# A change to a kernel

A Trainium2 kernel in raw Bass. Each change is traced through the code before it is run; then its result is given, and at the end why.

## The inputs

From the reference program:

~~~python
kernel_name = 'mk_xattn_ffn_d1_seqx_r8_42ee46'
~~~

The reference program's inputs, by name, type and shape:

~~~text
x: float32 [16, 100, 256]
ctx_2048: float32 [16, 1444, 256]
L0_xattn_Wq: float32 [256, 256]
L0_xattn_bq: float32 [256]
L0_xattn_Wkv: float32 [256, 512]
L0_xattn_bkv: float32 [512]
L0_xattn_Wp: float32 [256, 256]
L0_xattn_bp: float32 [256]
L0_ffn_Wr: float32 [256, 8]
L0_ffn_br: float32 [8]
L0_ffn_W1: float32 [256, 1024]
L0_ffn_b1: float32 [1024]
L0_ffn_W2: float32 [1024, 256]
L0_ffn_b2: float32 [256]
L0_ffn_A1: float32 [8, 16, 256]
L0_ffn_B1: float32 [8, 1024, 16]
L0_ffn_A2: float32 [8, 16, 1024]
L0_ffn_B2: float32 [8, 256, 16]
~~~

## The kernel

This version passes the check below. Parts that the changes do not touch are left out, as marked.

~~~python
from contextlib import ExitStack
import concourse.bass as bass
import numpy as np
from concourse import mybir
F32 = mybir.dt.float32
BF16 = mybir.dt.bfloat16
F16 = mybir.dt.float16
ALU = mybir.AluOpType
ACT = mybir.ActivationFunctionType
AX = mybir.AxisListType
RMAX = bass.bass_isa.ReduceOp.max
ds = bass.ds
P = 128
BATCH, SEQ, D = 16, 100, 256
H, HD = 16, 16
NQ = BATCH * SEQ
NK = 16 * 1444
E, R, FF = 8, 16, 1024
DC = D // P
FC = FF // P
LORA_SCALE = 2.0
EPS = 1e-5
QMAX = 127.0
PMAX = 255.0
SMIN = 1e-8
RNE = 12582912.0
INT_STEP = 2.0 ** -24
QT_TILES = 13
NQP = QT_TILES * P
XTILES = 16
TPS = 4
STEP = TPS * P
Q_STEPS = XTILES // TPS
K_STEPS = NK // STEP
STEPS = Q_STEPS + K_STEPS + 1
RING = 3
LOOP_AT = Q_STEPS + 1
LOOP_N = (STEPS - 1 - RING - LOOP_AT) // RING
BODIES = 12
CHUNKS = 2 * BODIES
CSTEP = 962
CSIZE = NK - (CHUNKS - 1) * CSTEP
CHALF = CSIZE // 2
JOBS = 2 * QT_TILES
BLOCKS, BODY_C = 4, 3
QB = NQ // BLOCKS
GROUPS, GT = 15, 4
BTILES = GROUPS * GT
TILES = BODY_C * BTILES + 1
LASTK = NK - P
DUP = BODY_C * BTILES * P - LASTK
YR = 5
LAG_SUM, LAG_PV = 1, 2
S2_RING = 3
SINGLE = (2, 6, 10, 14)
JOBS_AT = [1 if s in SINGLE else 2 for s in range(GROUPS)]
REGION = BTILES * P
REGIONS = [(0, REGION), (REGION, REGION), (2 * REGION, NK - 2 * REGION)]
KROWS = ((0, 0), (16, 0), (32, 0), (48, 1), (64, 1), (80, 2))
QROWS = ((0, 0), (16, 1), (32, 2), (48, 0), (64, 1), (80, 0))
NROW = 6 * HD
MROW = NROW + 3
SROWS = (0, 16, 32, 64, 80, 96)
HALVES = ((0, 48), (64, 112))
QS_PARTS = ((0, 7), (7, QT_TILES))
VCH = 20
VPARTS = GROUPS // 5
SLOTS_BLOCK = BODY_C * JOBS + 2
SLOTS_HEAD = BLOCKS * SLOTS_BLOCK + 2
assert sum(JOBS_AT) == JOBS and CSIZE % 2 == 0 and DUP == 64
assert Q_STEPS + 1 + RING * LOOP_N <= STEPS - 2
EPI_SLOT = 6
ITEMS = FC * E
BATCH_I = 8
AR, CR = 4, 16
R_STEPS = 8 + 2 * 9 + 1
class Step:
    def __init__(self, first, i=None):
        self.first, self.i = first, i
        self.n = first if i is None else first + RING * i
        self.r = first % RING
    def uses(self, since):
        u = (self.first - since) // RING + 1
        return u if self.i is None else u + self.i
    def __add__(self, k):
        return Step(self.first + k, self.i)
def prep_slots(eng, slot):
    for k in range(-1, LOOP_AT):
        slot(Step(k))
    with eng.Fori(0, LOOP_N) as i:
        for s in range(RING):
            slot(Step(LOOP_AT + s, i))
    for k in range(LOOP_AT + RING * LOOP_N, STEPS + 1):
        slot(Step(k))
def has(k, first=0):
    return k.i is not None or first <= k.first < STEPS
def build(nc, x, ctx, Wq, bq, Wkv, bkv, Wp, bp, Wr, br, W1, b1, W2, b2, A1, B1, A2, B2, out):
    stack = ExitStack()
    with stack:
        def sem(name):
            return stack.enter_context(nc.semaphore(name))
        def dram(name, shape, dt):
            return nc.dram_tensor(name, shape, dt, kind="Internal").ap()
        def tensors(st):
            return lambda name, shape, dt: st.enter_context(nc.sbuf_tensor(name, shape, dt))
# ... lines 106 to 112 left out
        psum = stack.enter_context(nc.psum_tensor("psum", [P, 8, 512], F32))
        sb = tensors(stack)
# ... lines 115 to 126 left out
        O = sb("O", [SEQ, BLOCKS * H + 1, BLOCKS, HD], F32)
# ... lines 128 to 145 left out
        with ExitStack() as st:
            sb = tensors(st)
            K3 = sb("K3", [P, 2, NK], BF16)
            QT = sb("QT", [P, 3, NQP], BF16)
            QS = sb("QS", [P, NQP], BF16)
# ... lines 151 to 154 left out
            mT = sb("mT", [3 * QT_TILES, P], BF16)
            vwin = sb("vwin", [P, VPARTS, VCH, HD], F16)
            vxw = sb("vxw", [P, HD], F16)
            acc_s = sb("acc_s", [P, QB], F32)
            rsum = sb("rsum", [SEQ, BLOCKS], F32)
            with ExitStack() as st2:
                sb = tensors(st2)
                y = sb("y", [P, YR, GT, QB], F32)
                yx = sb("yx", [P, QB], F32)
                xh = sb("xh", [P, YR, GT, QB], F16)
                xhx = sb("xhx", [P, QB], F16)
            with ExitStack() as st2:
                sb = tensors(st2)
                vin = sb("vin", [P, VCH, D], F32)
                vo = sb("vo", [P, H, VCH, HD], F16)
                vinx = sb("vinx", [P, D], F32)
                vox = sb("vox", [P, H, HD], F16)
        with ExitStack() as st:
            sb = tensors(st)
            x1 = sb("x1", [SEQ, BATCH, D], F32)
            wp = sb("wp", [P, DC, D], F32)
            bp_r = sb("bp_r", [SEQ, D], F32)
            st2n = sb("st2n", [SEQ, 3, BATCH], F32)
            hT = sb("hT", [P, DC, NQ], F32)
            wr = sb("wr", [P, DC, E], F32)
            br_r = sb("br_r", [SEQ, E], F32)
            lg = sb("lg", [SEQ, 4, BATCH, E], F32)
            lgs = sb("lgs", [SEQ, 2, BATCH], F32)
            iota_e = sb("iota_e", [SEQ, E], F32)
            combT = sb("combT", [E, NQ], F32)
            combS = sb("combS", [E, QB], F32)
            sel_e = sb("sel_e", [E, E, P], F32)
            combB = sb("combB", [P, E, QB], F32)
            w1 = sb("w1", [P, DC, FF], F32)
            w2 = sb("w2", [P, FC, D], F32)
            b1c = sb("b1c", [P, FC], F32)
            b2_r = sb("b2_r", [E, D], F32)
            a1T = sb("a1T", [P, DC, P], F32)
            b1T = sb("b1T", [R * E, FF], F32)
            a2T = sb("a2T", [P, FC, P], F32)
            b2x = sb("b2x", [P, 2, D], F32)
            mask_d = sb("mask_d", [P, E], F32)
            t1d = sb("t1d", [P, E, QB], F32)
            mix = sb("mix", [P, FC, QB], F32)
            t2s = sb("t2s", [P, 2, QB], F32)
            res = sb("res", [SEQ, BLOCKS, D], F32)
            iota_i = sb("iota_i", [SEQ, E], mybir.dt.int32)
            with ExitStack() as st2:
                sb = tensors(st2)
                attn = sb("attn", [SEQ, BATCH, D], F32)
                sq2 = sb("sq2", [SEQ, BATCH, D], F32)
                oT = sb("oT", [P, DC, QB], F32)
                a1 = sb("a1", [P, D], F32)
                a2 = sb("a2", [P, FF], F32)
                b1n = sb("b1n", [P, FC, E, R], F32)
                b2n = sb("b2n", [P, DC, 2, 4, 32], F32)
            with ExitStack() as st2:
                sb = tensors(st2)
                act_a = sb("act_a", [P, AR, QB], F32)
                act_c = sb("act_c", [P, CR, QB], F32)
        pool_passed, sp_passed, pe_passed = sem("pool_passed"), sem("sp_passed"), sem("pe_passed")
        weights_in, x_in, ident_ready, zeroed = sem("weights_in"), sem("x_in"), sem("ident_ready"), sem("zeroed")
# ... lines 217 to 232 left out
        k1_in, qs_in = [sem(f"k1_in{j}") for j in range(2)], [sem(f"qs_in{j}") for j in range(2)]
        k_in = [sem(f"k_in{r}") for r in range(3)]
        q_in, m_in = sem("q_in"), sem("m_in")
        v_in = [sem(f"v_in{q}") for q in range(VPARTS)]
        vxw_in = sem("vxw_in")
        main_init, ones_ready, ring_init = sem("main_init"), sem("ones_ready"), sem("ring_init")
        s1_ready, s1_free = sem("s1_ready"), sem("s1_free")
        m_step, m3_ready, mt_copied = sem("m_step"), sem("m3_ready"), sem("mt_copied")
        s2_ready, exp_done = sem("s2_ready"), sem("exp_done")
        summed, summed_x = sem("summed"), sem("summed_x")
        rounded_y, rounded_yx = sem("rounded_y"), sem("rounded_yx")
        table_ready = sem("table_ready")
        pv_done, pv_done_x = sem("pv_done"), sem("pv_done_x")
        evicted, rsum_done = sem("evicted"), sem("rsum_done")
        fw_in, x1_in, out_stored = sem("fw_in"), sem("x1_in"), sem("out_stored")
        b2n_zero, f_const, f_zero = sem("b2n_zero"), sem("f_const"), sem("f_zero")
        w_turned, w_ready, attn_ready = sem("w_turned"), sem("w_ready"), sem("attn_ready")
        o_turned, oT_ready, o_proj, x1_ready = sem("o_turned"), sem("oT_ready"), sem("o_proj"), sem("x1_ready")
        ln2_step, ln2_root, h_turned, hT_ready = sem("ln2_step"), sem("ln2_root"), sem("h_turned"), sem("hT_ready")
        logits, r_step, r_exp, comb_ready = sem("logits"), sem("r_step"), sem("r_exp"), sem("comb_ready")
        comb_turned, combT_ready, comb_spread = sem("comb_turned"), sem("combT_ready"), sem("comb_spread")
# ... lines 254 to 256 left out
        def wait_prep_stores(eng):
            for r in range(RING):
                last = Step(STEPS - 1 - (STEPS - 1 - r) % RING)
                eng.wait_ge(k_stored[r], 48 * last.uses(r))
                eng.wait_ge(v_stored[r], 16 * last.uses(Q_STEPS + (r - Q_STEPS) % RING))
        def kv_psum(j):
            return psum[:, 2 + j, :]
        ct_psum, kt_psum = psum[:, 0:2, :], psum[:, 6:8, :]
        def qi_psum(c):
            return psum[:, 2 * c:2 * c + 2, :].rearrange("p a n -> p (a n)").bitcast(BF16)
        def s1_buf(n):
            return psum[:, 2 * (n % 2):2 * (n % 2) + 2, :]
        def s2_bank(j):
            return psum[:, 4 + j % S2_RING, 0:QB]
        ACC = psum[:, 7, 0:QB]
        def block_of(h, b):
            return BLOCKS * h + b
        def groups_before(h, b, c):
            return BODY_C * GROUPS * block_of(h, b) + GROUPS * c
        def tiles_before(h, b, c):
            return TILES * block_of(h, b) + 1 + BTILES * c
        def body_of(h, b, c):
            return BODIES * h + BODY_C * b + c
        PRO_SLOTS = BODIES * JOBS + 2
        def s1_at(h, b, c, pass1):
            if pass1:
                return PRO_SLOTS + SLOTS_HEAD * h + SLOTS_BLOCK * b + JOBS * c
            return PRO_SLOTS + SLOTS_HEAD * (H - 1) + 2 * b
        def bodies(eng, body, head_start=lambda h, pass1: None):
            with eng.Fori(0, H - 1) as h:
                head_start(h, True)
                with eng.Fori(0, BLOCKS) as b:
                    body(h, b, 0, True)
                    with eng.Fori(1, BODY_C) as c:
                        body(h, b, c, True, later=True)
                body(h, None, None, True)
            head_start(H - 1, False)
            with eng.Fori(0, BLOCKS) as b:
                body(H - 1, b, 0, False)
                with eng.Fori(1, BODY_C) as c:
                    body(H - 1, b, c, False, later=True)
        FW = 16 * (10 + E + E * DC)
        T2 = psum[:, 4:6, 0:QB]
        def item(i):
            pair, e, f2 = i // (2 * E), i % (2 * E) // 2, i % 2
            return 2 * pair + f2, e, 2 * (pair % 2) + f2
        def pool_after(pool):
            pool.wait_ge(s1_free, 2 + s1_at(H - 1, BLOCKS, 0, False) + 2)
            pool.memset(b2n[:], 0.0).then_inc(b2n_zero, 1)
            pool.iota(iota_i[:], pattern=[[1, E]], base=0, channel_multiplier=0).then_inc(f_const, 1)
            pool.memset(sel_e[:], 0.0).then_inc(f_zero, 1)
            pool.memset(mask_d[:], 0.0).then_inc(f_zero, 1)
            pool.wait_ge(f_zero, 2)
            pool.affine_select(out=sel_e[:], in_=sel_e[:], compare_op=ALU.not_equal, fill=1.0, base=0,
                               pattern=[[-1, E], [0, P]], channel_multiplier=1).then_inc(f_const, 1)
            seen = 2
            for step, value in ((0, 1.0), (1, -1.0)):
                for r in range(R):
                    m = mask_d[:, step:E]
                    pool.affine_select(out=m, in_=m, compare_op=ALU.not_equal, fill=value, base=-r,
                                       pattern=[[-R, E - step]], channel_multiplier=1).then_inc(f_zero, 1)
                    seen += 1
                    pool.wait_ge(f_zero, seen)
            pool.sem_inc(f_const, 1)
            with pool.Fori(0, BLOCKS) as b:
                for i in range(ITEMS):
                    f, e, _ = item(i)
                    pool.wait_ge(c_made, AR + ITEMS * b + i + 1)
                    if e == 0:
                        if i < 2:
                            pool.wait_ge(block_done, b)
                        pool.sem_inc(pool_passed, 1)
                        pool.tensor_scalar(mix[:, f, :], act_c[:, i % CR, :], 1.0, 0.0, ALU.mult, ALU.add)\
                            .then_inc(mixed, 1)
                    else:
                        pool.wait_ge(mixed, CR + ITEMS * b + i - 1)
                        pool.tensor_tensor(mix[:, f, :], mix[:, f, :], act_c[:, i % CR, :], ALU.add).then_inc(mixed, 1)
        def act_after(act):
# ... lines 335 to 351 left out
            act.activation(combT[:].rearrange("p (b n) -> p b n", b=BLOCKS), psum[0:E, 0:4, 0:QB], ACT.Copy)\
                .then_inc(combT_ready, 1)
            with act.Fori(0, BLOCKS) as b:
                for e in range(E):
                    act.wait_ge(comb_spread, E * b + e + 1)
# ... lines 357 to 359 left out
                for i in range(ITEMS):
                    f, e, bank = item(i)
                    act.wait_ge(p_ready, ITEMS * b + i + 1)
                    act.wait_ge(c_made, ITEMS * b + i + 1)
                    act.activation(act_a[:, i % AR, :], psum[:, bank, 0:QB], ACT.Gelu_apprx_tanh, bias=b1c[:, f:f + 1])\
                        .then_inc(a_ready, 1)
                act.wait_ge(t2_done_c, CR // BATCH_I + (ITEMS // BATCH_I) * (b + 1))
                act.wait_ge(block_done, b)
                act.activation(t2s[:], T2, ACT.Copy).then_inc(t2_copied, 1)
        def dve_after(dve):
            dve.wait_ge(x1_in, 16)
            dve.wait_ge(fw_in, FW)
            rows = O[:, 1:, :, :].rearrange("p (h b) s d -> p (b s) h d", h=H)
            for hh in range(H):
                last = dve.tensor_tensor(attn[:, :, hh * HD:(hh + 1) * HD], rows[:, :, hh, :],
                                         vscale[0:SEQ, hh * HD:(hh + 1) * HD].unsqueeze(1).to_broadcast([SEQ, BATCH, HD]),
                                         ALU.mult)
            last.then_inc(attn_ready, 1)
            dve.tensor_tensor(x1[:], x1[:], bp_r[:].unsqueeze(1).to_broadcast([SEQ, BATCH, D]), ALU.add)\
                .then_inc(ln2_step, 1)
            dve.wait_ge(ln2_step, 1)
# ... lines 381 to 385 left out
            for b in range(BLOCKS):
                dve.wait_ge(o_proj, b + 1)
                at = 2 * (b % 2)
                dve.tensor_tensor(x1[:, BLOCKS * b:BLOCKS * (b + 1), :], psum[0:SEQ, at:at + 2, :].rearrange("p a (s n) -> p (a s) n", n=D),
                                  x1[:, BLOCKS * b:BLOCKS * (b + 1), :], ALU.add).then_inc(x1_ready, 1)
            dve.wait_ge(x1_ready, BLOCKS)
            dve.tensor_reduce(st2n[:, 0, :], x1[:], AX.X, ALU.add).then_inc(ln2_step, 1)
            dve.wait_ge(ln2_step, 2)
            dve.tensor_scalar(st2n[:, 1, :], st2n[:, 0, :], 1.0 / D, None, ALU.mult).then_inc(ln2_step, 1)
# ... lines 395 to 409 left out
            def then(ins):
                nonlocal n
                n += 1
                ins.then_inc(r_step, 1)
                dve.wait_ge(r_step, n)
            def per_row(v):
                return v.unsqueeze(2).to_broadcast([SEQ, BATCH, E])
            p, q, s0 = lg[:, 1, :, :], lg[:, 0, :, :], lgs[:, 0, :]
            iota_b = iota_e[:].unsqueeze(1).to_broadcast([SEQ, BATCH, E])
            dve.wait_ge(logits, 1)
            dve.wait_ge(f_const, 3)
            then(dve.tensor_tensor(lg[:, 0, :, :], psum[0:SEQ, 4, 0:BATCH * E].rearrange("p (t e) -> p t e", e=E),
                                   br_r[:].unsqueeze(1).to_broadcast([SEQ, BATCH, E]), ALU.add))
# ... lines 423 to 445 left out
            with dve.Fori(0, BLOCKS) as b:
# ... lines 447 to 449 left out
                for e in range(E):
                    last = dve.tensor_scalar(t1d[:, e, :], psum[:, 6, 0:QB], mask_d[:, e:e + 1], None, ALU.mult)
                last.then_inc(t1d_ready, 1)
                for i in range(ITEMS):
# ... lines 454 to 461 left out
                        .then_inc(c_made, 1)
                dve.wait_ge(rows_ready, b + 1)
                dve.wait_ge(out_stored, 16 * b)
                dve.tensor_tensor(res[:], psum[0:SEQ, 6:8, :].rearrange("p a (s n) -> p (a s) n", n=D),
                                  x1[:, ds(BLOCKS * b, BLOCKS), :], ALU.add).then_inc(block_done, 1)
        def pe_after(pe):
            pe.wait_ge(fw_in, FW)
            pe.wait_ge(s1_free, 2 + s1_at(H - 1, BLOCKS, 0, False) + 2)
            for c in range(DC):
                last = pe.transpose(psum[:, 0, c * P:(c + 1) * P], a1[:, c * P:(c + 1) * P], identf[:])
            last.then_inc(w_turned, 1)
            for c in range(FC):
                last = pe.transpose(psum[:, 1 + c // 4, c % 4 * P:(c % 4 + 1) * P], b1n[:, c, :, :].rearrange("p e r -> p (e r)"), identf[:])
            last.then_inc(w_turned, 1)
            for c in range(FC):
                last = pe.transpose(psum[:, 3 + c // 4, c % 4 * P:(c % 4 + 1) * P], a2[:, c * P:(c + 1) * P], identf[:])
            last.then_inc(w_turned, 1)
            for half in range(2):
                for c in range(DC):
                    last = pe.transpose(psum[:, 5, (half * DC + c) * P:(half * DC + c + 1) * P],
                                        b2n[:, c, half, :, :].rearrange("p g r -> p (g r)"), identf[:])
            last.then_inc(w_turned, 1)
            pe.wait_ge(attn_ready, 1)
# ... lines 485 to 527 left out
            def t2_batch(b, k):
                pe.wait_ge(c_made, AR + ITEMS * b + BATCH_I * (k + 1))
                if k == 0:
                    pe.wait_ge(t2_copied, b)
                for f2 in range(2):
                    for g in range(4):
                        i = BATCH_I * k + 2 * g + f2
                        f, e, _ = item(i)
                        last = pe.matmul(psum[32 * g:32 * g + R, 4 + e // 4, 0:QB], a2T[:, f, e * R:(e + 1) * R],
                                         act_c[:, i % CR, :], start=(f == 0), stop=(f == FC - 1), skip_group_check=True)
                last.then_inc(t2_done_c, 1)
# ... lines 539 to 580 left out
        def _(sp):
            sp.dma_start(wkv[:], Wkv.rearrange("(c p) n -> p c n", p=P)).then_inc(weights_in, 16)
            sp.dma_start(wq[:], Wq.rearrange("(c p) n -> p c n", p=P)).then_inc(weights_in, 16)
            sp.dma_start(bkv_r[:], bkv.partition_broadcast(P)).then_inc(weights_in, 16)
            sp.dma_start(bq_r[:], bq.partition_broadcast(P)).then_inc(weights_in, 16)
            full = NQ // P
            sp.dma_start(xn[:, 0:full, :], x_rows[0:full * P, :].rearrange("(t p) d -> p t d", p=P)).then_inc(x_in, 16)
            sp.dma_start(xn[0:NQ - full * P, full, :], x_rows[full * P:NQ, :]).then_inc(x_in, 16)
            def key_row(k):
                if k.i is None and k.first == STEPS - 1:
                    return NK - STEP
                return (k.n - Q_STEPS) * STEP
            def load(k):
                if not has(k, Q_STEPS):
                    return
                if k.i is not None or k.first >= Q_STEPS + RING:
                    sp.wait_ge(src_turned, k.n - RING + 1)
                sp.dma_start(src[:, k.r, :, :], ctx_rows[ds(key_row(k), STEP), :].rearrange("(t p) d -> p t d", p=P))\
                    .then_inc(src_in[k.r], 16)
            def store_v(k):
                if not has(k, Q_STEPS):
                    return
                sp.wait_ge(biased, TPS * (k.n + 1))
                if k.i is None and k.first == STEPS - 1:
                    sp.dma_start(v32_d[(TILES - 1) * P:TILES * P, :], kv[:, k.r, TPS - 1, D:2 * D])\
                        .then_inc(v_stored[k.r], 16)
                else:
                    sp.dma_start(v32_d[ds(key_row(k), STEP), :].rearrange("(t p) d -> p t d", p=P),
                                 kv[:, k.r, :, D:2 * D]).then_inc(v_stored[k.r], 16)
# ... lines 610 to 625 left out
            def slot(k):
                load(k + RING)
                store_v(k)
                store_k(k + -1)
# ... lines 630 to 635 left out
            sp.wait_ge(v_max, STEPS - Q_STEPS)
            def load_region(head, parity, r):
                at, size = REGIONS[r]
                for row, i in KROWS:
                    sp.dma_start(K3[row:row + HD, parity, at:at + size],
                                 kT_d[i, ds(head * HD, HD), at:at + size]).then_inc(k_in[r], 16)
            def load_q(head, ring):
                for row, i in QROWS:
                    sp.dma_start(QT[row:row + HD, ring, :], qT_d[i, ds(head * HD, HD), 0:NQP]).then_inc(q_in, 16)
            def load_qs(head, piece):
                first, end = QS_PARTS[piece]
                for row in SROWS:
                    sp.dma_start(QS[row:row + HD, first * P:end * P], qi_d[ds(head * HD, HD), first * P:end * P])\
                        .then_inc(qs_in[piece], 16)
            def load_k1(head, cp, j):
                for k, (top, end) in enumerate(HALVES):
                    keys = ds((2 * cp + j) * CSTEP + k * CHALF, CHALF)
                    sp.dma_start(K1[top:end, j, 0:CHALF], kT_d[:, ds(head * HD, HD), keys]).then_inc(k1_in[j], 16)
            def after_job(slot):
                sp.wait_ge(s1_ready, slot + 1)
            for piece in range(2):
                load_qs(0, piece)
            for j in range(2):
                load_k1(0, 0, j)
            load_q(0, 0)
            for r in range(3):
                load_region(0, 0, r)
            sp.wait_ge(q_in, 96)
            load_q(1, 1)
            for r in range(3):
                sp.wait_ge(k_in[r], 96)
                load_region(1, 1, r)
            with sp.Fori(0, 9) as c:
                sp.wait_ge(vo_ready, c)
                sp.dma_start(vin[:], v32_d[ds(c * VCH * P, VCH * P), :].rearrange("(t p) d -> p t d", p=P))\
                    .then_inc(vin_in, 16)
                after_job(JOBS * c + QT_TILES - 1)
                load_k1(0, c + 1, 0)
                after_job(JOBS * c + JOBS - 1)
                load_k1(0, c + 1, 1)
                sp.wait_ge(vo_ready, c + 1)
                sp.dma_start(v_d.rearrange("(h c) p n -> c p h n", c=9)[ds(c, 1), :, :, :].rearrange("c p h n -> (c p) h n"),
                             vo[:].rearrange("p h t d -> p h (t d)")).then_inc(vo_stored, 16)
            sp.dma_start(vinx[:], v32_d[(TILES - 1) * P:TILES * P, :]).then_inc(vx_in, 16)
            sp.wait_ge(vx_zero, 1)
            sp.dma_start(vx_d.rearrange("h p d -> p h d"), vox[:]).then_inc(vx_stored, 16)
            for c in range(9, BODIES):
                after_job(JOBS * c + QT_TILES - 1)
                load_k1((c + 1) // BODIES, (c + 1) % BODIES, 0)
                if c == BODIES - 1:
                    after_job(JOBS * c + QT_TILES + QS_PARTS[0][1] - 1)
                    load_qs(1, 0)
                after_job(JOBS * c + JOBS - 1)
                load_k1((c + 1) // BODIES, (c + 1) % BODIES, 1)
                if c == BODIES - 1:
                    load_qs(1, 1)
            sp.wait_ge(vx_stored, 16)
            sp.wait_ge(vo_stored, 16 * 9)
            for q in range(VPARTS):
                sp.dma_start(vwin[:, q, :, :].rearrange("p t d -> p (t d)"), v_d[q, :, :]).then_inc(v_in[q], 16)
            sp.dma_start(vxw[:], vx_d[0, :, :]).then_inc(vxw_in, 16)
            def next_values(h, b, c, last, head_end):
                carry = 0 if last else (BODY_C * b + c + 1) // BODIES
                base = s1_at(h, b, c, True) + 2
                nxt = BODY_C * b + c + 1
                head = h + 1 + nxt // BODIES
                for q in range(VPARTS):
                    if not last and q == 0:
                        after_job(base + QT_TILES - 1)
                        load_k1(head % H, nxt % BODIES, 0)
                    if not last and q == 1 and head_end:
                        after_job(base + QT_TILES + QS_PARTS[0][1] - 1)
                        load_qs((h + 2) % H, 0)
                    if not last and q == 2:
                        after_job(base + JOBS - 1)
                        load_k1(head % H, nxt % BODIES, 1)
                        if head_end:
                            load_qs((h + 2) % H, 1)
                    sp.wait_ge(pv_done, YR + groups_before(h, b, c) + 5 * (q + 1))
                    sp.dma_start(vwin[:, q, :, :].rearrange("p t d -> p (t d)"),
                                 v_d[ds((h + carry) * 9 + 3 * ((c + 1) % BODY_C) + q, 1), :, :]
                                 .rearrange("a p n -> (a p) n")).then_inc(v_in[q], 16)
            def blocks(h, b, last, refill):
                head = (h if last else h + (b + 1) // BLOCKS)
                for c in range(BODY_C):
                    next_values(h, b, c, last, refill and c == BODY_C - 1)
                    if c == 0:
                        sp.wait_ge(pv_done_x, block_of(h, b) + 1)
                        sp.dma_start(vxw[:], vx_d[ds(head, 1), :, :].rearrange("a p n -> (a p) n"))\
                            .then_inc(vxw_in, 16)
                    if refill:
                        nxt = (h + 2) % H
                        load_region(nxt, h % 2, c)
            with sp.Fori(0, H - 1) as h:
                sp.wait_ge(q_in, 96 * (h + 2))
                load_q((h + 2) % H, (h + 2) % 3)
                with sp.Fori(0, BLOCKS - 1) as b:
                    blocks(h, b, False, False)
                blocks(h, BLOCKS - 1, False, True)
            with sp.Fori(0, BLOCKS) as b:
                blocks(H - 1, b, True, False)
            for j in range(2):
                sp.wait_ge(k1_in[j], 32 * (BODIES * H + 1))
            for piece in range(2):
                sp.wait_ge(qs_in[piece], 96 * (H + 1))
            sp.wait_ge(s1_free, 2 + s1_at(H - 1, BLOCKS, 0, False) + 2)
            sp.dma_start(x1[:], x.rearrange("b s d -> s b d")).then_inc(x1_in, 16)
            sp.dma_start(wp[:], Wp.rearrange("(c p) n -> p c n", p=P)).then_inc(fw_in, 16)
            sp.dma_start(bp_r[:], bp.partition_broadcast(SEQ)).then_inc(fw_in, 16)
            sp.dma_start(wr[:], Wr.rearrange("(c p) n -> p c n", p=P)).then_inc(fw_in, 16)
            sp.dma_start(br_r[:], br.partition_broadcast(SEQ)).then_inc(fw_in, 16)
            sp.dma_start(w1[:], W1.rearrange("(c p) n -> p c n", p=P)).then_inc(fw_in, 16)
            sp.dma_start(w2[:], W2.rearrange("(c p) n -> p c n", p=P)).then_inc(fw_in, 16)
            sp.dma_start(b1c[:], b1.rearrange("(c p) -> p c", p=P), allow_slow_non_contiguous=True).then_inc(fw_in, 16)
            sp.dma_start(b2_r[:], b2.partition_broadcast(E)).then_inc(fw_in, 16)
            sp.dma_start(a1[:], A1.rearrange("e r d -> (e r) d")).then_inc(fw_in, 16)
            sp.dma_start(a2[:], A2.rearrange("e r f -> (e r) f")).then_inc(fw_in, 16)
            sp.wait_ge(b2n_zero, 1)
            for e in range(E):
                sp.dma_start(b1n[:, :, e, :], B1[e].rearrange("(c p) r -> p c r", p=P)).then_inc(fw_in, 16)
            for e in range(E):
                for c in range(DC):
                    sp.dma_start(b2n[:, c, e // 4, e % 4, 0:R], B2[e, c * P:(c + 1) * P, :]).then_inc(fw_in, 16)
            with sp.Fori(0, BLOCKS) as b:
                sp.wait_ge(block_done, b + 1)
                sp.dma_start(out.rearrange("b s d -> s b d")[:, ds(BLOCKS * b, BLOCKS), :], res[:]).then_inc(out_stored, 16)
            sp.wait_ge(out_stored, 16 * BLOCKS)
        @block.gpsimd
        def _(pool):
# ... lines 765 to 773 left out
            pool.wait_ge(zeroed, 9)
            diag = dict(compare_op=ALU.not_equal, fill=1.0, base=0, pattern=[[-1, P]], channel_multiplier=1)
            pool.affine_select(out=identf[:], in_=identf[:], **diag).then_inc(ident_ready, 1)
            pool.affine_select(out=identb[:], in_=identb[:], **diag).then_inc(ident_ready, 1)
            for g in range(4):
                pool.affine_select(out=sel[:], in_=sel[:], compare_op=ALU.not_equal, fill=1.0,
                                   base=-32 * g, pattern=[[-1, HD + 1]], channel_multiplier=1).then_inc(zeroed, 1)
                pool.wait_ge(zeroed, 10 + g)
            pool.memset(ones_x[0:DUP, :], 0.0).then_inc(ident_ready, 1)
# ... lines 783 to 829 left out
            pool.wait_ge(ring_init, 2)
            def body(h, b, c, pass1, later=False):
                if b is None:
                    return
                if not later:
                    pool.wait_ge(exp_done, S2_RING + tiles_before(h, b, 0))
                    pool.wait_ge(pv_done_x, block_of(h, b))
                    pool.sem_inc(pool_passed, 1)
                    pool.tensor_scalar(xhx[:], yx[:], INT_STEP, 0.0, ALU.mult, ALU.add).then_inc(rounded_yx, 1)
                for g in range(GROUPS):
                    pool.wait_ge(exp_done, S2_RING + tiles_before(h, b, c) + GT * (g + 1))
                    pool.wait_ge(pv_done, groups_before(h, b, c) + g + 1)
                    pool.sem_inc(pool_passed, 1)
                    pool.tensor_scalar(xh[:, g % YR, :, :], y[:, g % YR, :, :], INT_STEP, 0.0, ALU.mult, ALU.add)\
                        .then_inc(rounded_y, 1)
            bodies(pool, body)
            pool_after(pool)
        @block.scalar
        def _(act):
            act.wait_ge(ln_step, 6)
            act.activation(stat[:, 2, :], stat[:, 1, :], ACT.Sqrt).then_inc(ln_root, 1)
            act.wait_ge(weights_in, 64)
            act.mul(wq[:], wq[:], HD ** -0.5).then_inc(wq_scaled, 1)
            act.mul(bq_r[:], bq_r[:], HD ** -0.5).then_inc(wq_scaled, 1)
            def slot(k):
# ... lines 855 to 861 left out
                if has(j):
                    act.wait_ge(k_turned, j.n + 1)
                    if j.i is not None or j.first >= RING:
                        act.wait_ge(k_stored[j.r], 48 * (j.uses(j.r) - 1))
                        act.wait_ge(part2, j.n - RING + 1)
                    act.activation(part[0][:, j.r, :, :], kt_psum, ACT.Copy).then_inc(part0, 1)
                    act.wait_ge(rest0, j.n + 1)
                    act.activation(part[1][:, j.r, :, :], rest[:, j.r, :, :], ACT.Copy).then_inc(part1, 1)
            prep_slots(act, slot)
            act.wait_ge(qi_turned, 1)
            for c in range(DC):
                act.activation(qintT[:, c, :], qi_psum(c)[:, 0:NQP], ACT.Copy).then_inc(qi_copied, 1)
            def mt_copy(head, at):
                act.wait_ge(s1_ready, at + 2)
                act.wait_ge(m_in, 16 * head)
                act.activation(mT[:], psum[0:3 * QT_TILES, 0, :].bitcast(BF16)[:, 0:P], ACT.Copy)\
                    .then_inc(mt_copied, 1)
                act.wait_ge(mt_copied, head + 1)
                act.sem_inc(s1_free, 2)
                act.dma_start(QT[NROW:MROW, head % 3, :].rearrange("r (t c) -> r t c", c=P), mT[:]).then_inc(m_in, 16)
# ... lines 882 to 887 left out
            act.wait_ge(table_ready, 1)
            def body(h, b, c, pass1, later=False):
                if b is None:
                    mt_copy(h + 1, s1_at(h, BLOCKS, 0, True))
# ... lines 892 to 915 left out
        def _(dve):
# ... lines 917 to 994 left out
            def job(cp, t, j, at, n):
                dve.wait_ge(s1_ready, at + n + 1)
                dve.tensor_reduce(mpart[:, t, ds(2 * cp + j, 1)], s1_buf(n)[:, :, 0:CHALF], AX.XY, ALU.max)\
                    .then_inc(s1_free, 1)
            def maxima(head, at):
                dve.wait_ge(s1_free, 2 + at)
                steps = 6 * head
                dve.tensor_reduce(mx[:, 0, :], mpart[:], AX.X, ALU.max).then_inc(m_step, 1)
# ... lines 1003 to 1030 left out
            def outputs(B, at, n):
                dve.wait_ge(s1_ready, at + n + 2)
                view = s1_buf(n)[0:SEQ, 0, 0:32 * BLOCKS].rearrange("p (s k) -> p s k", k=32)
                dve.reciprocal(rsum[:], view[:, :, HD]).then_inc(rsum_done, 1)
                dve.wait_ge(rsum_done, B + 1)
                dve.tensor_tensor(O[:, ds(B, 1), :, :].rearrange("p a s d -> p (a s) d"), view[:, :, 0:HD],
                                  rsum[:].unsqueeze(2).to_broadcast([SEQ, BLOCKS, HD]), ALU.mult).then_inc(s1_free, 2)
            def body(h, b, c, pass1, later=False):
                if b is None:
                    maxima(h + 1, s1_at(h, BLOCKS, 0, True))
# ... lines 1041 to 1059 left out
        def _(pe):
# ... lines 1061 to 1107 left out
            last.then_inc(qi_turned, 1)
            def job(head, cp, t, j, at, n, first=False):
                if t == 0:
                    pe.wait_ge(k1_in[j], 32 * (BODIES * head + cp + 1))
                for piece in range(2):
                    if first and j == 0 and t == QS_PARTS[piece][0]:
                        pe.wait_ge(qs_in[piece], 96 * (head + 1))
                pe.wait_ge(s1_free, at + n + 1)
                for k in range(2):
                    top, end = HALVES[k]
                    last = pe.matmul(s1_buf(n)[:, k, 0:CHALF], QS[top:end, t * P:(t + 1) * P], K1[top:end, j, 0:CHALF],
                                     start=True, stop=True)
                last.then_inc(s1_ready, 1)
            def maxima(head, at):
                pe.wait_ge(m3_ready, head + 1)
                pe.wait_ge(s1_free, at + 2)
                pe.transpose(psum[0:3 * QT_TILES, 0, :].bitcast(BF16)[:, 0:P], m3[:].rearrange("p a t -> p (a t)"),
                             identb[:]).then_inc(s1_ready, 2)
# ... lines 1126 to 1139 left out
            pe.wait_ge(ring_init, 2)
            pe.wait_ge(v_in[VPARTS - 1], 16)
            def turn_out(B, at, n):
                pe.wait_ge(evicted, B + 1)
                pe.wait_ge(s1_free, at + n + 1)
                for s in range(BLOCKS):
                    last = pe.matmul(s1_buf(n)[0:SEQ, 0, 32 * s:32 * s + HD + 1], acc_s[:, s * SEQ:(s + 1) * SEQ], sel[:],
                                     start=True, stop=True, skip_group_check=True)
                last.then_inc(s1_ready, 2)
            def sum_group(T, g, start):
                if g >= 0:
                    pe.wait_ge(exp_done, S2_RING + T + GT * (g + 1))
                for j in range(GT):
                    last = pe.matmul(ACC[32 * j:32 * j + HD + 1, :], ones[:], y[:, g % YR, j, :],
                                     start=(start and j > 0), stop=True, skip_group_check=True)
                last.then_inc(summed, 1)
            def value_group(before, g):
                if g >= 0 and g % 5 == 0:
                    pe.wait_ge(v_in[g // 5], 16 * (before + 1))
                pe.wait_ge(rounded_y, YR + g + 1 + GROUPS * before)
                for j in range(GT):
                    last = pe.matmul(ACC[32 * j:32 * j + HD, :], vwin[:, g % GROUPS // 5, GT * (g % 5) + j, :],
                                     xh[:, g % YR, j, :],
                                     start=False, stop=True, skip_group_check=True)
                last.then_inc(pv_done, 1)
            def body(h, b, c, pass1, later=False):
# ... lines 1166 to 1171 left out
                T = tiles_before(h, b, c)
                queries = QT[0:MROW, h % 3, ds(b * QB, QB)]
                done = extra = 0
                def score_tile(s, j):
                    if s < GROUPS:
                        t = GT * s + j
                        pe.wait_ge(exp_done, T + t + 1)
                        pe.matmul(s2_bank(t), K3[0:MROW, h % 2, ds(c * REGION + t * P, P)], queries,
                                  start=True, stop=True).then_inc(s2_ready, 1)
                def next_jobs(count):
                    nonlocal done
                    for _ in range(count if pass1 else 0):
                        job(h + 1, BODY_C * b + c, done % QT_TILES, done // QT_TILES, at, done + extra, not later)
                        done += 1
                for s in range(GROUPS):
# ... lines 1187 to 1205 left out
                    if not later and g == 1:
                        pe.wait_ge(vxw_in, 16 * (block_of(h, b) + 1))
                        pe.wait_ge(rounded_yx, block_of(h, b) + 1)
                        pe.matmul(ACC[0:HD, :], vxw[:], xhx[:], start=False, stop=True,
# ... lines 1210 to 1213 left out
                    if not later and s == EPI_SLOT:
                        turn_out(block_of(h, b), at, done)
                        extra = 2
            def head_start(h, pass1):
                pe.wait_ge(m_in, 16 * (h + 1))
                pe.wait_ge(q_in, 96 * (h + 1))
                for r in range(3):
                    pe.wait_ge(k_in[r], 96 * (h + 1))
                pe.sem_inc(pe_passed, 1)
            bodies(pe, body, head_start)
# ... lines 1224 to 1230 left out
_INS = ['x', 'ctx_2048', 'L0_xattn_Wq', 'L0_xattn_bq', 'L0_xattn_Wkv', 'L0_xattn_bkv', 'L0_xattn_Wp', 'L0_xattn_bp',
        'L0_ffn_Wr', 'L0_ffn_br', 'L0_ffn_W1', 'L0_ffn_b1', 'L0_ffn_W2', 'L0_ffn_b2', 'L0_ffn_A1', 'L0_ffn_B1',
        'L0_ffn_A2', 'L0_ffn_B2']
_OUTS = [((16, 100, 256), 'float32')]
def kernel(**inputs):
# ... lines 1236 to 1241 left out
    for name in _INS:
        a = _np.ascontiguousarray(inputs[name])
        arrays[f"in_{name}_dram"] = a
        args.append(nc.dram_tensor(f"in_{name}_dram", a.shape, _mybir.dt.from_np(a.dtype), kind="ExternalInput").ap())
    for i, (shape, dtype) in enumerate(_OUTS):
        dt = _mybir.dt.from_np(_np.dtype(dtype))
        args.append(nc.dram_tensor(f"out_{i}_dram", shape, dt, kind="ExternalOutput").ap())
# ... lines 1249 to 1253 left out
~~~

## The check

Each version is built for the chip and then run in the instruction-level simulator with its race detector on. The run must end, and the outputs must be finite and agree with the reference within bounds. A version can fail by a data race, a semaphore race, a deadlock, NaN or inf, wrong values, a read of memory that it has not written, or a refusal by the build. The simulator fills memory that was never written with NaN and refuses most reads of bytes that still belong to an earlier tile.

## Change 1, to the kernel above

~~~diff
--- before.py
+++ after.py
@@ -171,43 +171,43 @@
                 vox = sb("vox", [P, H, HD], F16)
         with ExitStack() as st:
             sb = tensors(st)
-            x1 = sb("x1", [SEQ, BATCH, D], F32)
+            a1 = sb("a1", [P, D], F32)
+            a2 = sb("a2", [P, FF], F32)
+            b1n = sb("b1n", [P, FC, E, R], F32)
+            b2n = sb("b2n", [P, DC, 2, 4, 32], F32)
             wp = sb("wp", [P, DC, D], F32)
             bp_r = sb("bp_r", [SEQ, D], F32)
+            wr = sb("wr", [P, DC, E], F32)
+            br_r = sb("br_r", [SEQ, E], F32)
+            sel_e = sb("sel_e", [E, E, P], F32)
+            w1 = sb("w1", [P, DC, FF], F32)
+            w2 = sb("w2", [P, FC, D], F32)
+            b1c = sb("b1c", [P, FC], F32)
+            b2_r = sb("b2_r", [E, D], F32)
+            mask_d = sb("mask_d", [P, E], F32)
+            iota_i = sb("iota_i", [SEQ, E], mybir.dt.int32)
+            x1 = sb("x1", [SEQ, BATCH, D], F32)
             st2n = sb("st2n", [SEQ, 3, BATCH], F32)
             hT = sb("hT", [P, DC, NQ], F32)
-            wr = sb("wr", [P, DC, E], F32)
-            br_r = sb("br_r", [SEQ, E], F32)
             lg = sb("lg", [SEQ, 4, BATCH, E], F32)
             lgs = sb("lgs", [SEQ, 2, BATCH], F32)
             iota_e = sb("iota_e", [SEQ, E], F32)
             combT = sb("combT", [E, NQ], F32)
             combS = sb("combS", [E, QB], F32)
-            sel_e = sb("sel_e", [E, E, P], F32)
             combB = sb("combB", [P, E, QB], F32)
-            w1 = sb("w1", [P, DC, FF], F32)
-            w2 = sb("w2", [P, FC, D], F32)
-            b1c = sb("b1c", [P, FC], F32)
-            b2_r = sb("b2_r", [E, D], F32)
             a1T = sb("a1T", [P, DC, P], F32)
             b1T = sb("b1T", [R * E, FF], F32)
             a2T = sb("a2T", [P, FC, P], F32)
             b2x = sb("b2x", [P, 2, D], F32)
-            mask_d = sb("mask_d", [P, E], F32)
             t1d = sb("t1d", [P, E, QB], F32)
             mix = sb("mix", [P, FC, QB], F32)
             t2s = sb("t2s", [P, 2, QB], F32)
             res = sb("res", [SEQ, BLOCKS, D], F32)
-            iota_i = sb("iota_i", [SEQ, E], mybir.dt.int32)
             with ExitStack() as st2:
                 sb = tensors(st2)
                 attn = sb("attn", [SEQ, BATCH, D], F32)
                 sq2 = sb("sq2", [SEQ, BATCH, D], F32)
                 oT = sb("oT", [P, DC, QB], F32)
-                a1 = sb("a1", [P, D], F32)
-                a2 = sb("a2", [P, FF], F32)
-                b1n = sb("b1n", [P, FC, E, R], F32)
-                b2n = sb("b2n", [P, DC, 2, 4, 32], F32)
             with ExitStack() as st2:
                 sb = tensors(st2)
                 act_a = sb("act_a", [P, AR, QB], F32)
@@ -244,7 +244,7 @@
         table_ready = sem("table_ready")
         pv_done, pv_done_x = sem("pv_done"), sem("pv_done_x")
         evicted, rsum_done = sem("evicted"), sem("rsum_done")
-        fw_in, x1_in, out_stored = sem("fw_in"), sem("x1_in"), sem("out_stored")
+        fw_in, x1_in, out_stored, loads_done = sem("fw_in"), sem("x1_in"), sem("out_stored"), sem("loads_done")
         b2n_zero, f_const, f_zero = sem("b2n_zero"), sem("f_const"), sem("f_zero")
         w_turned, w_ready, attn_ready = sem("w_turned"), sem("w_ready"), sem("attn_ready")
         o_turned, oT_ready, o_proj, x1_ready = sem("o_turned"), sem("oT_ready"), sem("o_proj"), sem("x1_ready")
@@ -301,23 +301,6 @@
             pair, e, f2 = i // (2 * E), i % (2 * E) // 2, i % 2
             return 2 * pair + f2, e, 2 * (pair % 2) + f2
         def pool_after(pool):
-            pool.wait_ge(s1_free, 2 + s1_at(H - 1, BLOCKS, 0, False) + 2)
-            pool.memset(b2n[:], 0.0).then_inc(b2n_zero, 1)
-            pool.iota(iota_i[:], pattern=[[1, E]], base=0, channel_multiplier=0).then_inc(f_const, 1)
-            pool.memset(sel_e[:], 0.0).then_inc(f_zero, 1)
-            pool.memset(mask_d[:], 0.0).then_inc(f_zero, 1)
-            pool.wait_ge(f_zero, 2)
-            pool.affine_select(out=sel_e[:], in_=sel_e[:], compare_op=ALU.not_equal, fill=1.0, base=0,
-                               pattern=[[-1, E], [0, P]], channel_multiplier=1).then_inc(f_const, 1)
-            seen = 2
-            for step, value in ((0, 1.0), (1, -1.0)):
-                for r in range(R):
-                    m = mask_d[:, step:E]
-                    pool.affine_select(out=m, in_=m, compare_op=ALU.not_equal, fill=value, base=-r,
-                                       pattern=[[-R, E - step]], channel_multiplier=1).then_inc(f_zero, 1)
-                    seen += 1
-                    pool.wait_ge(f_zero, seen)
-            pool.sem_inc(f_const, 1)
             with pool.Fori(0, BLOCKS) as b:
                 for i in range(ITEMS):
                     f, e, _ = item(i)
@@ -368,6 +351,7 @@
                 act.activation(t2s[:], T2, ACT.Copy).then_inc(t2_copied, 1)
         def dve_after(dve):
             dve.wait_ge(x1_in, 16)
+            dve.wait_ge(loads_done, 1)
             dve.wait_ge(fw_in, FW)
             rows = O[:, 1:, :, :].rearrange("p (h b) s d -> p (b s) h d", h=H)
             for hh in range(H):
@@ -465,6 +449,7 @@
                 dve.tensor_tensor(res[:], psum[0:SEQ, 6:8, :].rearrange("p a (s n) -> p (a s) n", n=D),
                                   x1[:, ds(BLOCKS * b, BLOCKS), :], ALU.add).then_inc(block_done, 1)
         def pe_after(pe):
+            pe.wait_ge(loads_done, 1)
             pe.wait_ge(fw_in, FW)
             pe.wait_ge(s1_free, 2 + s1_at(H - 1, BLOCKS, 0, False) + 2)
             for c in range(DC):
@@ -657,15 +642,7 @@
                 load_qs(0, piece)
             for j in range(2):
                 load_k1(0, 0, j)
-            load_q(0, 0)
-            for r in range(3):
-                load_region(0, 0, r)
-            sp.wait_ge(q_in, 96)
-            load_q(1, 1)
-            for r in range(3):
-                sp.wait_ge(k_in[r], 96)
-                load_region(1, 1, r)
-            with sp.Fori(0, 9) as c:
+            for c in range(9):
                 sp.wait_ge(vo_ready, c)
                 sp.dma_start(vin[:], v32_d[ds(c * VCH * P, VCH * P), :].rearrange("(t p) d -> p t d", p=P))\
                     .then_inc(vin_in, 16)
@@ -676,6 +653,14 @@
                 sp.wait_ge(vo_ready, c + 1)
                 sp.dma_start(v_d.rearrange("(h c) p n -> c p h n", c=9)[ds(c, 1), :, :, :].rearrange("c p h n -> (c p) h n"),
                              vo[:].rearrange("p h t d -> p h (t d)")).then_inc(vo_stored, 16)
+                if c in (0, 3):
+                    if c == 3:
+                        sp.wait_ge(q_in, 96)
+                    load_q(c // 3, c // 3)
+                if c < 6:
+                    if c >= 3:
+                        sp.wait_ge(k_in[c % 3], 96)
+                    load_region(c // 3, c // 3, c % 3)
             sp.dma_start(vinx[:], v32_d[(TILES - 1) * P:TILES * P, :]).then_inc(vx_in, 16)
             sp.wait_ge(vx_zero, 1)
             sp.dma_start(vx_d.rearrange("h p d -> p h d"), vox[:]).then_inc(vx_stored, 16)
@@ -715,7 +700,27 @@
                     sp.dma_start(vwin[:, q, :, :].rearrange("p t d -> p (t d)"),
                                  v_d[ds((h + carry) * 9 + 3 * ((c + 1) % BODY_C) + q, 1), :, :]
                                  .rearrange("a p n -> (a p) n")).then_inc(v_in[q], 16)
-            def blocks(h, b, last, refill):
+            def load_ffn(part):
+                if part == 0:
+                    sp.dma_start(wp[:], Wp.rearrange("(c p) n -> p c n", p=P)).then_inc(fw_in, 16)
+                    sp.dma_start(bp_r[:], bp.partition_broadcast(SEQ)).then_inc(fw_in, 16)
+                    sp.dma_start(wr[:], Wr.rearrange("(c p) n -> p c n", p=P)).then_inc(fw_in, 16)
+                    sp.dma_start(br_r[:], br.partition_broadcast(SEQ)).then_inc(fw_in, 16)
+                    sp.dma_start(w1[:], W1.rearrange("(c p) n -> p c n", p=P)).then_inc(fw_in, 16)
+                    sp.dma_start(w2[:], W2.rearrange("(c p) n -> p c n", p=P)).then_inc(fw_in, 16)
+                    sp.dma_start(b1c[:], b1.rearrange("(c p) -> p c", p=P), allow_slow_non_contiguous=True).then_inc(fw_in, 16)
+                if part == 1:
+                    sp.dma_start(b2_r[:], b2.partition_broadcast(E)).then_inc(fw_in, 16)
+                    sp.dma_start(a1[:], A1.rearrange("e r d -> (e r) d")).then_inc(fw_in, 16)
+                    sp.dma_start(a2[:], A2.rearrange("e r f -> (e r) f")).then_inc(fw_in, 16)
+                    for e in range(E):
+                        sp.dma_start(b1n[:, :, e, :], B1[e].rearrange("(c p) r -> p c r", p=P)).then_inc(fw_in, 16)
+                if part == 2:
+                    sp.wait_ge(b2n_zero, 1)
+                    for e in range(E):
+                        for c in range(DC):
+                            sp.dma_start(b2n[:, c, e // 4, e % 4, 0:R], B2[e, c * P:(c + 1) * P, :]).then_inc(fw_in, 16)
+            def blocks(h, b, last, refill, ffn=False):
                 head = (h if last else h + (b + 1) // BLOCKS)
                 for c in range(BODY_C):
                     next_values(h, b, c, last, refill and c == BODY_C - 1)
@@ -723,6 +728,8 @@
                         sp.wait_ge(pv_done_x, block_of(h, b) + 1)
                         sp.dma_start(vxw[:], vx_d[ds(head, 1), :, :].rearrange("a p n -> (a p) n"))\
                             .then_inc(vxw_in, 16)
+                    if ffn:
+                        load_ffn(c)
                     if refill:
                         nxt = (h + 2) % H
                         load_region(nxt, h % 2, c)
@@ -732,30 +739,21 @@
                 with sp.Fori(0, BLOCKS - 1) as b:
                     blocks(h, b, False, False)
                 blocks(h, BLOCKS - 1, False, True)
-            with sp.Fori(0, BLOCKS) as b:
+            for r in range(3):
+                sp.wait_ge(k_in[r], 96 * (H + 1))
+            blocks(H - 1, 0, True, False, ffn=True)
+            with sp.Fori(1, BLOCKS) as b:
                 blocks(H - 1, b, True, False)
             for j in range(2):
                 sp.wait_ge(k1_in[j], 32 * (BODIES * H + 1))
             for piece in range(2):
                 sp.wait_ge(qs_in[piece], 96 * (H + 1))
+            for q in range(VPARTS):
+                sp.wait_ge(v_in[q], 16 * (BODIES * H + 1))
+            sp.wait_ge(vxw_in, 16 * (BLOCKS * H + 1))
+            sp.sem_inc(loads_done, 1)
             sp.wait_ge(s1_free, 2 + s1_at(H - 1, BLOCKS, 0, False) + 2)
             sp.dma_start(x1[:], x.rearrange("b s d -> s b d")).then_inc(x1_in, 16)
-            sp.dma_start(wp[:], Wp.rearrange("(c p) n -> p c n", p=P)).then_inc(fw_in, 16)
-            sp.dma_start(bp_r[:], bp.partition_broadcast(SEQ)).then_inc(fw_in, 16)
-            sp.dma_start(wr[:], Wr.rearrange("(c p) n -> p c n", p=P)).then_inc(fw_in, 16)
-            sp.dma_start(br_r[:], br.partition_broadcast(SEQ)).then_inc(fw_in, 16)
-            sp.dma_start(w1[:], W1.rearrange("(c p) n -> p c n", p=P)).then_inc(fw_in, 16)
-            sp.dma_start(w2[:], W2.rearrange("(c p) n -> p c n", p=P)).then_inc(fw_in, 16)
-            sp.dma_start(b1c[:], b1.rearrange("(c p) -> p c", p=P), allow_slow_non_contiguous=True).then_inc(fw_in, 16)
-            sp.dma_start(b2_r[:], b2.partition_broadcast(E)).then_inc(fw_in, 16)
-            sp.dma_start(a1[:], A1.rearrange("e r d -> (e r) d")).then_inc(fw_in, 16)
-            sp.dma_start(a2[:], A2.rearrange("e r f -> (e r) f")).then_inc(fw_in, 16)
-            sp.wait_ge(b2n_zero, 1)
-            for e in range(E):
-                sp.dma_start(b1n[:, :, e, :], B1[e].rearrange("(c p) r -> p c r", p=P)).then_inc(fw_in, 16)
-            for e in range(E):
-                for c in range(DC):
-                    sp.dma_start(b2n[:, c, e // 4, e % 4, 0:R], B2[e, c * P:(c + 1) * P, :]).then_inc(fw_in, 16)
             with sp.Fori(0, BLOCKS) as b:
                 sp.wait_ge(block_done, b + 1)
                 sp.dma_start(out.rearrange("b s d -> s b d")[:, ds(BLOCKS * b, BLOCKS), :], res[:]).then_inc(out_stored, 16)
@@ -842,7 +840,28 @@
                     pool.sem_inc(pool_passed, 1)
                     pool.tensor_scalar(xh[:, g % YR, :, :], y[:, g % YR, :, :], INT_STEP, 0.0, ALU.mult, ALU.add)\
                         .then_inc(rounded_y, 1)
-            bodies(pool, body)
+            def ffn_constants(h, pass1):
+                if pass1:
+                    return
+                for r in range(3):
+                    pool.wait_ge(k_in[r], 96 * (H + 1))
+                pool.memset(b2n[:], 0.0).then_inc(b2n_zero, 1)
+                pool.iota(iota_i[:], pattern=[[1, E]], base=0, channel_multiplier=0).then_inc(f_const, 1)
+                pool.memset(sel_e[:], 0.0).then_inc(f_zero, 1)
+                pool.memset(mask_d[:], 0.0).then_inc(f_zero, 1)
+                pool.wait_ge(f_zero, 2)
+                pool.affine_select(out=sel_e[:], in_=sel_e[:], compare_op=ALU.not_equal, fill=1.0, base=0,
+                                   pattern=[[-1, E], [0, P]], channel_multiplier=1).then_inc(f_const, 1)
+                seen = 2
+                for step, value in ((0, 1.0), (1, -1.0)):
+                    for r in range(R):
+                        m = mask_d[:, step:E]
+                        pool.affine_select(out=m, in_=m, compare_op=ALU.not_equal, fill=value, base=-r,
+                                           pattern=[[-R, E - step]], channel_multiplier=1).then_inc(f_zero, 1)
+                        seen += 1
+                        pool.wait_ge(f_zero, seen)
+                pool.sem_inc(f_const, 1)
+            bodies(pool, body, ffn_constants)
             pool_after(pool)
         @block.scalar
         def _(act):
~~~

### Trace

1. The diff in order.
 - Layout: a1, a2, b1n, b2n, wp, bp_r, wr, br_r, sel_e, w1, w2, b1c, b2_r, mask_d and iota_i become the first tensors of the FFN stack. x1 and the rest follow, and st2 keeps attn, sq2 and oT.
 - One new semaphore, loads_done.
 - pool_after loses its s1_free wait and its constants block.
 - dve_after and pe_after gain `wait_ge(loads_done, 1)`.
 - SP prologue: `Fori(0, 9)` becomes a Python loop, and load_q and load_region for heads 0 and 1 move into its trips 0 to 5.
 - load_ffn(part) is added, called at c = 0, 1, 2 of head 15, block 0, after waits on k_in. Block 0 is peeled from the last Fori.
 - SP adds final waits on v_in and vxw_in, then the increment of loads_done. The late weight loads go.
 - Pool runs ffn_constants at the start of head 15.

2. Which old bytes do the early tensors cover? K3 is the first tensor of the earlier stack and takes 2 * 23104 * 2 = 92416 bytes per partition. Parity 0 is bytes 0 to 46207. The early set is a1 1024, a2 4096, b1n 4096, b2n 2048 (11264); wp 2048, bp_r 1024, wr 64, br_r 32 (14432); sel_e 4096, w1 8192, w2 8192 (34912); b1c 32, b2_r 1024, mask_d 32, iota_i 32 (36032). The end is 36032, below 46208, with 10176 bytes spare for padding. x1 runs from 36032 to 52416 and crosses into parity 1, but its DMA still follows the final s1_free wait.

3. Does anything read parity 0 during head 15? The score matmul reads `K3[0:MROW, h % 2, ...]`, which for h = 15 is parity 1. The last parity 0 reader is head 14. SP at h = 14, block 3, waits `pv_done, YR + groups_before + 5 * (q + 1)` up to the last group of each region before `load_region(nxt, h % 2, c)`. PE issues the value matmuls after the scores they depend on, so head 14's region reads precede that reload.

4. Can the reload at h = 14 still be landing? It writes head (14 + 2) % 16 = 0 into parity 0, a redundant load. The count per region is head 0 (96), head 1 (96) and fifteen loop trips: 17 * 96 = 1632 = 96 * (H + 1). SP waits for this before its first FFN DMA, and Pool waits for the same value before its memsets. It is the whole total, so no subset of increments can meet it. The Trainium skill on DMA states that only the full count shows landing, and here it is the full count. Both writers are ordered.

5. Does Pool's wait also order it behind PE's reads? The chain is PE pv_done, SP wait, reload DMA, k_in, Pool. This holds for each of the three regions. K3's rows 96 to 98 are not reloaded, but their PE reads belong to the same matmuls and are covered by pv_done.

6. Constants and b2n. Pool zeroes b2n, raises b2n_zero to 1, then SP's part 2 waits for 1 before the sixteen b2n DMAs. Pool reaches the block after head 14 and before head 15's first rounding. SP reaches part 2 after pv_done of head 15's third body, later than the increment. No cycle forms. f_zero is 2 after the memsets and each mask select waits its own increment (3 up to 34). f_const gets iota, sel_e and sem_inc, 3 in all, matching DVE's wait. In pass 1 the function returns without an instruction.

7. Removed Pool wait on s1_free: what did it guard in pool_after? The next Pool write is mix, after `c_made >= AR + ITEMS * b + i + 1`. c_made comes from DVE, which is behind x1_in, loads_done and fw_in, and x1 was issued only after s1_free. So mix stays behind the attention phase.

8. fw_in total: part 0 has 7 DMAs, part 1 has 3 + 8, part 2 has 16, which is 34 * 16 = 544. FW = 16 * (10 + 8 + 16) = 544. All sources are external inputs. Every fw tensor lies in the set of step 2, so none is loaded over live bytes.

9. Previously fw loads came after all attention loads; now fw_in can be full while vwin or vxw loads are in flight. Is that ordered? v_in[q] gets 1 initial plus one per body, 16 * 12 = 192 bodies, so 16 * 193 = 16 * (BODIES * H + 1), as waited. vxw_in gets 1 + 64, waited as 16 * 65. k1_in and qs_in keep their waits. Then loads_done rises once, and both DVE and PE wait on it. The redundant QT load at h = 14 has no direct 96 * 17 wait before or after. SP still issues the later value loads and x1 behind it on one queue. The Trainium skill on DMA says one queue alone does not order completion across engines, so this is a small residue. It is not newly exposed: a2T, b2x and t1d, which cover QT's bytes, are reached only through w_turned or DVE work, behind loads_done, whose loads were issued many bodies after the QT load.

10. Do act_a and act_c (6400 + 25600 = 32000 bytes) reach a live tensor in the new order? attn plus sq2 is 32768 bytes, so they fall inside those two, as before. a1, a2, b1n and b2n no longer sit in that stack and nothing overwrites them. Their move leaves the total the same: the end stays at 168544 bytes from the base. attn lands on the y area; DVE writes it after x1_in, and s1_free's last increment follows eviction, which follows the final sums and value matmuls.

11. SP prologue. c = 0: K1 loads wait s1_ready 13 and 26, then load_q(0, 0) and region 0. c = 1, 2: regions 1, 2. c = 3: q_in >= 96, load_q(1, 1), k_in[0] >= 96, load_region(1, 1, 0). c = 4, 5: regions 1, 2. c = 6 to 8: no region load. Could PE need K3 or QT before SP issues them? The printed prologue jobs read only QS and K1, and q_in and k_in are waited in head_start, after the 312 prologue jobs. Trip 0 needs jobs 12 and 25, and vo_ready >= 1. No cycle. The left-out slots of pe and pool before ring_init are not shown; nothing printed ties them to q_in or k_in.

12. Unrolled operands: c, h = 15 and b = 0 are Python integers. load_k1 with integers matches the trips c = 9 to 11. next_values with last set skips the K1 and QS loads, and its greatest v_d index is 15 * 9 + 8 = 143, the last of 144. The peeled block 0 plus Fori(1, 4) gives four blocks. `wait_ge(vo_ready, 0)` is trivially met.

13. Forecast: no fault was found. The riskiest new access is Pool's memset of b2n and SP's weight DMAs into K3 parity 0 while head 15 runs, closed by `wait_ge(k_in[r], 96 * (H + 1))` together with the 36032-byte bound. Residual doubt lies in the redundant QT load and the left-out lines. The version should pass.

Verdict before the run: it passes the check (chance of passing: 86 in 100).

### Result

The version passed the check. It also gave the right result on a Trainium2 chip.

## Why change 1 passed

A near version failed with a data race:

~~~text
RaceCondition: Single-core race (core 0)
WRITE(t1d) without proper synchronization with prior op WRITE(vwin) that updates v_in0 to 3088, but this WRITE only waited on v_in0 >= 3072. The prior op is SDMA packets on HWDGE queue of SP (qSPDynamicHW) engines 0,1,2,3,4,5,6,7,8,9,10,11,12,13,14,15 (#2328 on engine 0).
Prior Instruction I-1321 :  SP DMACopy wait:S[pv_done]>=R[SP_tmp_1318] out=[dt.float16@vwin_set:[[960, 128], [1, 320]]] in=[dt.float16@v_int_set+5529600:[[320, 128], [1, 320]]] queue=qSPDynamicHW mode=Copy oob_is_err=True cce_op=AluOpType.bypass single_packet=False ant_dge_precooked=True  update:S[v_in0]+=16
[cut]
~~~

From that version to this one:

~~~diff
--- before.py
+++ after.py
@@ -245,5 +245,5 @@
         pv_done, pv_done_x = sem("pv_done"), sem("pv_done_x")
         evicted, rsum_done = sem("evicted"), sem("rsum_done")
-        fw_in, x1_in, out_stored = sem("fw_in"), sem("x1_in"), sem("out_stored")
+        fw_in, x1_in, out_stored, loads_done = sem("fw_in"), sem("x1_in"), sem("out_stored"), sem("loads_done")
         b2n_zero, f_const, f_zero = sem("b2n_zero"), sem("f_const"), sem("f_zero")
         w_turned, w_ready, attn_ready = sem("w_turned"), sem("w_ready"), sem("attn_ready")
@@ -352,4 +352,5 @@
         def dve_after(dve):
             dve.wait_ge(x1_in, 16)
+            dve.wait_ge(loads_done, 1)
             dve.wait_ge(fw_in, FW)
             rows = O[:, 1:, :, :].rearrange("p (h b) s d -> p (b s) h d", h=H)
@@ -449,4 +450,5 @@
                                   x1[:, ds(BLOCKS * b, BLOCKS), :], ALU.add).then_inc(block_done, 1)
         def pe_after(pe):
+            pe.wait_ge(loads_done, 1)
             pe.wait_ge(fw_in, FW)
             pe.wait_ge(s1_free, 2 + s1_at(H - 1, BLOCKS, 0, False) + 2)
@@ -747,4 +749,8 @@
             for piece in range(2):
                 sp.wait_ge(qs_in[piece], 96 * (H + 1))
+            for q in range(VPARTS):
+                sp.wait_ge(v_in[q], 16 * (BODIES * H + 1))
+            sp.wait_ge(vxw_in, 16 * (BLOCKS * H + 1))
+            sp.sem_inc(loads_done, 1)
             sp.wait_ge(s1_free, 2 + s1_at(H - 1, BLOCKS, 0, False) + 2)
             sp.dma_start(x1[:], x.rearrange("b s d -> s b d")).then_inc(x1_in, 16)
~~~

The place most likely to break is the end of attention. Each `v_in[q]` receives 1 + 192 loads, 16 * 193 = 3088, but PE's last wait is `16 * (before + 1)` with `before` = 191, so 3072. The last reload of `vwin` has no reader and no wait of its own.

The old kernel issued the weight loads after it. Many of them span 128 partitions, so they use all 16 engines. By the Trainium skill on DMA, a semaphore increment lands only after that engine's earlier writes, so the full `FW` likely covered the reload. Change 1 moves those loads to block 0 of head 15. `x1` still follows, but its slowest dimension is 100, which gives 10 engines, while the message lists engines 0 to 15 for the reload. So `x1_in` likely does not cover it.

The near version's message names exactly this: `WRITE(t1d)` against `WRITE(vwin)`, with 3072 waited where 3088 was due. This version adds `sp.wait_ge(v_in[q], 16 * (BODIES * H + 1))`, the `vxw_in` wait and `sp.sem_inc(loads_done, 1)`, and DVE waits for it before `t1d`. The deciding rule, that for loads issued from SP a reuse of bytes must follow the full count of the last load, or of a later load on the same queue that uses all of that load's engines that move those bytes, comes from the message and the skill page.

The trace in hindsight. Step 9 decided it: it asks what orders the last `vwin` load once `fw_in` fills early, and counts 193 and 65 correctly. Its list "a2T, b2x and t1d, which cover QT's bytes" is false: `b1T` spans 89440 to 93536 and `QT` begins at 92416, so `b1T` overlaps too. The same step closes the last QT load with "issued many bodies after the QT load", which is distance and no order. The likely closure is that the later 16-engine `vwin` loads raise `v_in` only after each engine's earlier writes. Step 10 ("attn lands on the y area") rests on left-out tensors, and step 11 on left-out prologue lines. The pass settles the doubts about QT and the prologue for the simulator; the chip run shows only a right result.

To carry over. When DMA loads are moved earlier, check which earlier-issued loads their semaphore used to cover, above all a last reload that nobody reads, and whether any remaining later DMA uses as many engines.
